# A change to a kernel

A Trainium2 kernel in raw Bass. Each change is traced through the code before it is run; then its result is given, and at the end why.

## The inputs

The reference program's inputs, by name, type and shape:

~~~text
x: float32 [8, 112, 512]
ctx_2048: float32 [8, 375, 512]
mask_BxS2_ik0: int32 [8, 375]
L0_xattn_ln1_w: float32 [512]
L0_xattn_ln1_b: float32 [512]
L0_xattn_ln2_w: float32 [512]
L0_xattn_ln2_b: float32 [512]
L0_xattn_maa_x: float32 [512]
L0_xattn_maa_w1: float32 [512, 160]
L0_xattn_maa_w2: float32 [5, 32, 512]
L0_xattn_maa_stack: float32 [5, 512]
L0_xattn_time_decay: float32 [512]
L0_xattn_decay_w1: float32 [512, 64]
L0_xattn_decay_w2: float32 [64, 512]
L0_xattn_faaaa: float32 [32, 16]
L0_xattn_Wr: float32 [512, 512]
L0_xattn_Wk: float32 [512, 512]
L0_xattn_Wv: float32 [512, 512]
L0_xattn_Wg: float32 [512, 512]
L0_xattn_Wo: float32 [512, 512]
L0_xattn_gn_w: float32 [512]
L0_xattn_gn_b: float32 [512]
L0_xattn_ffn_maa_k: float32 [512]
L0_xattn_ffn_maa_r: float32 [512]
L0_xattn_ffn_Wk: float32 [512, 512]
L0_xattn_ffn_Wr: float32 [512, 512]
L0_xattn_ffn_Wv: float32 [512, 512]
L1_xattn_ln1_scale: float32 [512]
L1_xattn_ln1_offset: float32 [512]
L1_xattn_wq1: float32 [512, 2048]
L1_xattn_bq1: float32 [2048]
L1_xattn_wk1: float32 [512, 2048]
L1_xattn_bk1: float32 [2048]
L1_xattn_wv1: float32 [512, 2048]
L1_xattn_bv1: float32 [2048]
L1_xattn_wo1: float32 [2048, 512]
L1_xattn_bo1: float32 [512]
L1_xattn_bias_k1: float32 [1, 1, 16, 128]
L1_xattn_bias_v1: float32 [1, 1, 16, 128]
L1_xattn_ln2_scale: float32 [512]
L1_xattn_ln2_offset: float32 [512]
L1_xattn_wq2: float32 [512, 2048]
L1_xattn_bq2: float32 [2048]
L1_xattn_wk2: float32 [512, 2048]
L1_xattn_bk2: float32 [2048]
L1_xattn_wv2: float32 [512, 2048]
L1_xattn_bv2: float32 [2048]
L1_xattn_wo2: float32 [2048, 512]
L1_xattn_bo2: float32 [512]
L1_xattn_bias_k2: float32 [1, 1, 16, 128]
L1_xattn_bias_v2: float32 [1, 1, 16, 128]
L1_xattn_ln_mlp_scale: float32 [512]
L1_xattn_ln_mlp_offset: float32 [512]
L1_xattn_w_fc1: float32 [512, 2048]
L1_xattn_b_fc1: float32 [2048]
L1_xattn_w_fc2: float32 [2048, 512]
L1_xattn_b_fc2: float32 [512]
L2_xattn_q_w: float32 [512, 512]
L2_xattn_q_b: float32 [512]
L2_xattn_kv_w: float32 [512, 1024]
L2_xattn_kv_b: float32 [1024]
L2_xattn_out_w: float32 [512, 512]
L2_xattn_out_b: float32 [512]
L2_xattn_postnorm_w: float32 [512]
L2_xattn_mlp_w1: float32 [512, 2048]
L2_xattn_mlp_b1: float32 [2048]
L2_xattn_mlp_w2: float32 [2048, 512]
L2_xattn_mlp_b2: float32 [512]
L3_xattn_w_q: float32 [512, 512]
L3_xattn_w_k: float32 [512, 512]
L3_xattn_w_v: float32 [512, 512]
L3_xattn_w_o: float32 [512, 512]
L3_xattn_alpha: float32 []
~~~

## The kernel

This version passes the check below. Parts that the changes do not touch are left out, as marked.

~~~python
from contextlib import ExitStack
import numpy as np
import concourse.bass as bass
from concourse import mybir
F32 = mybir.dt.float32
F32R = mybir.dt.float32r
I32 = mybir.dt.int32
ACT = mybir.ActivationFunctionType
ALU = mybir.AluOpType
AX = mybir.AxisListType
P = 128
B, T, D = 8, 112, 512
S = 375
SP = S + 1
C = D // P
NT = B * T
HALF = NT // 2
HB = B // 2
H0, S0 = 32, 16
HK, G = 4, 4
KTILES = [(0, 128), (128, 128), (256, SP - 256)]
KTILES2 = KTILES + [(SP, T)]
SK2 = SP + T
H2, D2 = 16, 32
GAP = -1.0e30
SCALE1 = 128.0 ** -0.5
SCALE2 = 1.0 / D2
SCALE3 = float(D) ** -0.5
VECTORS = [
    ("ln1_w", 4), ("ln1_b", 4), ("maa_x", 4), ("maa_0", 4), ("maa_1", 4), ("maa_2", 4), ("maa_3", 4),
    ("maa_4", 4), ("time_decay", 4), ("u", 4), ("gn_w", 4), ("gn_b", 4), ("ln2_w", 4), ("ln2_b", 4),
    ("ffn_maa_k", 4), ("ffn_maa_r", 4),
    ("a1_s", 4), ("a1_o", 4), ("a2_s", 4), ("a2_o", 4), ("am_s", 4), ("am_o", 4), ("post_w", 4),
    ("q2_b", 4), ("k2_b", 4), ("alpha", 1),
    ("bq1", 16), ("bk1", 16), ("bq2", 16), ("bk2", 16), ("bias_k1", 16), ("bias_k2", 16),
    ("b_fc1", 16), ("mlp_b1", 16),
]
VEC_AT, _n = {}, 0
for _name, _w in VECTORS:
    VEC_AT[_name] = (_n, _w)
    _n += _w
NVEC = _n
ROWS = ["bo1", "bo2", "b_fc2", "v2_b", "out_b", "mlp_b2"]
UNIQUE = (["k", "r", "v", "g", "o", "fr", "fk", "fv"]
          + [f"{w}{layer}_{g}" for layer in (1, 2) for g in range(G) for w in "qkvo"]
          + [f"m1{w}_{g}" for g in range(4) for w in "ab"]
# ... lines 47 to 49 left out
ORDER = ["k", "r", "v", "g", "o"] + UNIQUE
NSLOT = 4
def build(nc, x_in, ctx_in, ctxT_in, prev_in, s0_in, mask_in, w_in, vec_in, rows_in, bv_in,
# ... lines 53 to 55 left out
    def sem(name):
        return stack.enter_context(nc.semaphore(name))
    class Engine:
        def __init__(self, eng, name):
            self.eng, self.sem, self.count, self.seen = eng, sem(name), 0, {}
        def wait(self, *tokens):
            for token in tokens:
                if token is None:
                    continue
                if isinstance(token, list):
                    self.wait(*token)
                    continue
                s, n = token
                if self.seen.get(s.name, 0) < n:
                    self.eng.wait_ge(s, n)
                    self.seen[s.name] = n
        def done(self, instruction):
            self.count += 1
            instruction.then_inc(self.sem, 1)
            return (self.sem, self.count)
        def last(self):
            return (self.sem, self.count) if self.count else None
    pe = Engine(nc.tensor, "pe_done")
# ... lines 79 to 82 left out
    class Stream:
        def __init__(self, name):
            self.sem, self.count = sem(name), 0
        def start(self, dst, src, *after):
            sp.wait((self.sem, self.count) if self.count else None, *after)
            sp.eng.dma_start(dst, src).then_inc(self.sem, 16)
            self.count += 16
            return (self.sem, self.count)
    def sb(name, shape, dt=F32):
        return phase[-1].enter_context(nc.sbuf_tensor(name, shape, dt))
    def new_phase(keep=()):
        tokens = [e.last() for e in (pe, act, dve, pool)] + list(keep)
        for e in (pe, act, dve, pool, sp):
            e.wait(*tokens)
        if len(phase) > 1:
            phase.pop().close()
        phase.append(ExitStack())
        stack.enter_context(phase[-1])
    Wh = sb("W_hi", [P, NSLOT, C, D], F32R)
    Wl = sb("W_lo", [P, NSLOT, C, D], F32R)
    Wraw = sb("W_raw", [P, C, D])
    X = sb("residual", [T, B, D])
    Hh = sb("act_hi", [P, C, NT], F32R)
    Hl = sb("act_lo", [P, C, NT], F32R)
    vec = sb("vectors", [P, NVEC])
    ident = sb("ident", [P, P])
    stats = sb("stats", [T, 2, 6])
    mv = sb("mean_var", [T, 2, 2])
    rstd = sb("rstd", [T, 2, 2])
    minus_half = sb("minus_half", [T, 1])
    bank = [stack.enter_context(nc.psum_tensor(f"bank{i}", [P, 512], F32)) for i in range(8)]
    def V(name, i, n=P):
        return vec[0:n, VEC_AT[name][0] + i:VEC_AT[name][0] + i + 1]
    class Ring:
        def __init__(self, banks):
            self.banks, self.free, self.at = banks, {b: None for b in banks}, 0
        def take(self):
            i = self.banks[self.at % len(self.banks)]
            self.at += 1
            pe.wait(self.free[i])
            return i
    const = sem("const")
    n_const = 0
    for dst, src in ((vec[:], vec_in), (ident[:], ident_in), (X[:], x_in.rearrange("b t d -> t b d"))):
        nc.sync.dma_start(dst, src).then_inc(const, 16)
        n_const += 16
    constants = (const, n_const)
# ... lines 130 to 139 left out
    def stage_next_weight():
        n = w_state["staged"]
        if n < len(ORDER):
            w_state["loaded"] = w_stream.start(Wraw[:], w_in[UNIQUE.index(ORDER[n])], w_state["raw_free"])
            w_state["staged"] += 1
# ... lines 145 to 165 left out
    class Weight:
        def __init__(self, name):
            self.n = w_state["use"]
            assert ORDER[self.n] == name, (ORDER[self.n], name)
            w_state["use"] += 1
            self.slot = self.n % NSLOT
        def need(self):
            pe.wait(w_ready[self.n])
        def block(self, c, a, n):
            return Wh[:, self.slot, c, a:a + n], Wl[:, self.slot, c, a:a + n]
        def give_up(self):
            w_free[self.n] = [pe.last()]
            split_weights()
    stage_next_weight()
    split_weights()
    def mm3(dst, left, right, first, last):
        nc.tensor.matmul(dst, left[0], right[0], start=first, stop=False)
        nc.tensor.matmul(dst, left[0], right[1], start=False, stop=False)
        return nc.tensor.matmul(dst, left[1], right[0], start=False, stop=last)
    def split_psum(src, hi, lo, ready, free=(), bias=None):
        act.wait(ready, *free)
        if bias is None:
            t_hi = act.done(nc.scalar.copy(hi, src))
        else:
            t_hi = act.done(nc.scalar.activation(hi, src, ACT.Identity, bias=bias))
        dve.wait(ready, t_hi, *free)
        if bias is None:
            t_lo = dve.done(nc.vector.tensor_tensor(lo, src, hi.bitcast(F32), ALU.subtract))
        else:
            t_lo = dve.done(nc.vector.scalar_tensor_tensor(
                out=lo, in0=src, scalar=bias, in1=hi.bitcast(F32), op0=ALU.add, op1=ALU.subtract))
        return [t_hi, t_lo]
    def split_sbuf(src, hi, lo, ready, free=()):
        act.wait(ready, *free)
        t_hi = act.done(nc.scalar.copy(hi, src))
        pool.wait(ready, t_hi, *free)
        t_lo = pool.done(nc.gpsimd.tensor_tensor(lo, src, hi.bitcast(F32), ALU.subtract))
        return [t_hi, t_lo]
    def inverse_root(b, src, eps, ready):
        dve.wait(ready)
        t = dve.done(nc.vector.tensor_scalar(rstd[:, b % 2, 1:2], src, eps, None, ALU.add))
        pool.wait(t)
        return pool.done(nc.gpsimd.tensor_tensor(rstd[:, b % 2, 0:1], rstd[:, b % 2, 1:2],
                                                 minus_half[:], ALU.pow))
    def normalise(b, src, z, ready, z_free, eps=1e-5):
        dve.wait(ready)
        t = dve.done(nc.vector.bn_stats(stats[:, b % 2, :], src))
        dve.wait(t)
        t = dve.done(nc.vector.bn_aggr(mv[:, b % 2, :], stats[:, b % 2, :]))
        t = inverse_root(b, mv[:, b % 2, 1:2], eps, t)
        dve.wait(t, z_free)
        return dve.done(nc.vector.tensor_scalar(z, src, mv[:, b % 2, 0:1], rstd[:, b % 2, 0:1],
                                                ALU.subtract, ALU.mult))
    def turn(ring, z, ready):
        i = ring.take()
        pe.wait(ready)
        for c in range(C):
            m = nc.tensor.transpose(bank[i][:, c * T:(c + 1) * T], z[:, c * P:(c + 1) * P], ident[0:T, 0:T])
        return i, pe.done(m)
    def to_channel_major(ring, b, src, z, scale, offset, dst, ready, z_free, norm=True):
        t = normalise(b, src, z, ready, z_free) if norm else ready
        i, t_turn = turn(ring, z, t)
        act.wait(t_turn)
        ts = []
        for c in range(C):
            ts.append(act.done(nc.scalar.activation(dst(c), bank[i][:, c * T:(c + 1) * T], ACT.Identity,
                                                    scale=V(scale, c), bias=V(offset, c))))
        ring.free[i] = ts
        return ts, t_turn
    new_phase()
    ring = Ring(list(range(8)))
    Z = sb("z", [T, 2, D])
# ... lines 238 to 264 left out
    for dst, src in ((prev[:], prev_in), (s0[:], s0_in), (maa_w1[:], maa_w1_in), (maa_w2[:], maa_w2_in[0:P]),
                     (maa_w24[:], maa_w2_in[P:P + 32]), (dec_w1[:], dec_w1_in), (dec_w2[:], dec_w2_in),
                     (heads[:], heads_in), (place[:], place_in), (pick_in[:], pick_in_dram)):
        nc.sync.dma_start(dst, src).then_inc(c0, 16)
        n += 16
    for e in (pe, act, dve, pool):
# ... lines 271 to 280 left out
    def flat(ap):
        return ap.rearrange("p b t -> p (b t)")
    for half in range(2):
# ... lines 284 to 314 left out
        ring.free[i1] = ring.free[i2] = t_th
# ... lines 316 to 339 left out
        def project(weight, t_in):
            weight.need()
            for o in range(C):
                i = ring.take()
                for c in range(C):
                    pe.wait(t_in[c])
                    m = mm3(bank[i][:, 0:HALF], weight.block(c, o * P, P), (Xh[c], Xl[c]), c == 0, c == C - 1)
                yield o, i, pe.done(m)
            state["x_free"] = pe.last()
            weight.give_up()
# ... lines 350 to 357 left out
        ring.free[i] = t = act.done(nc.scalar.activation(thd[:], bank[i][0:64, 0:HALF], ACT.Tanh))
# ... lines 359 to 370 left out
        for j, name, dst, ts in ((0, "k", kT, t_k), (3, "r", rT, t_r)):
# ... lines 372 to 399 left out
        def sum_rows(o, d, s, t):
            j = yring[o % 2]
            pe.wait(t)
            if d == 0 and o >= 2:
                pe.wait(t_y[o % 2])
            yb_free[s] = t = pe.done(nc.tensor.matmul(
                bank[j][:, 0:HALF], place[:, S0 - 1 - d:S0 - 1 - d + P], flat(yb[:, s]),
                start=d == 0, stop=d == S0 - 1))
            if d == S0 - 1:
                dve.wait(t, t_att[o])
                t_y[o % 2] = t_att[o] = dve.done(nc.vector.tensor_tensor(
                    flat(att[:, o]), bank[j][:, 0:HALF], flat(att[:, o]), ALU.add))
        vring = Ring([i for i in range(8) if i not in yring])
        vring.free = {i: ring.free[i] for i in vring.banks}
# ... lines 414 to 439 left out
        ring.free[yring[0]] = ring.free[yring[1]] = [t_y[0], t_y[1]]
# ... lines 441 to 481 left out
        wo = Weight("o")
# ... lines 483 to 494 left out
    ring = Ring(list(range(8)))
    Z = sb("z1", [T, 2, D])
# ... lines 497 to 521 left out
        ts = {}
        for half in range(2):
# ... lines 524 to 545 left out
        ring.free[i] = t = act.done(nc.scalar.activation(rr[:, b, :], bank[i][0:T, :], ACT.Sigmoid))
# ... lines 547 to 552 left out
    for half in range(2):
# ... lines 554 to 579 left out
        ring.free[i] = t = dve.done(nc.vector.tensor_tensor(f_tmp[:, b % 2, :], bank[i][0:T, :], rr[:, b, :], ALU.mult))
# ... lines 581 to 584 left out
    Z = sb("z2", [T, 1, D])
    ctx_raw = sb("ctx_raw", [P, C, SP])
    cxh = sb("ctx_hi", [P, 2, C, SP], F32R)
    cxl = sb("ctx_lo", [P, 2, C, SP], F32R)
    qg = sb("q_group", [P, HK, NT])
    qh = sb("q_hi", [P, HK, T], F32R)
    ql = sb("q_lo", [P, HK, T], F32R)
    Kh = sb("K_hi", [P, HK, SP], F32R)
    Kl = sb("K_lo", [P, HK, SP], F32R)
    Vt = sb("V", [P, 3, D])
    Pm = sb("probs", [T, HK, SP])
    PT = sb("probs_T", [P, HK, 3, T])
# ... lines 597 to 599 left out
    mxs = sb("max", [T, HK])
    nb = sb("minus_max", [T, HK])
    ssum = sb("sum", [T, HK])
    rsum = sb("inv_sum", [T, HK])
# ... lines 604 to 607 left out
    def add_rows(name, ready):
        t_row = row_stream.start(row, rows_in[ROWS.index(name)], ready)
        dve.wait(t_row)
        return [dve.done(nc.vector.tensor_tensor(X[:, b, :], X[:, b, :], row, ALU.add)) for b in range(B)]
    def norm_all(ring, scale, offset, y, x_ready, h_free):
        t_h = [None] * B
        z_free = None
        y_free = [None, None]
        for b in range(B):
            s = b % 2
            act.wait(y_free[s])
            ts, z_free = to_channel_major(ring, b, X[:, b, :], Z[:, 0, :], scale, offset, lambda c: y[:, s, c, :],
                                          x_ready[b] if x_ready else None, z_free)
            cols = slice(b * T, (b + 1) * T)
            t_h[b] = y_free[s] = split_sbuf(y[:, s], Hh[:, :, cols], Hl[:, :, cols], ts, [h_free])
        return t_h
# ... lines 624 to 626 left out
    def load_ctx(n):
        if n < len(units):
            ctx_loaded[0] = ctx_stream.start(ctx_raw[:], ctxT_in[units[n][2]], ctx_raw_free[0])
    load_ctx(0)
    cx_free, cx_ready = [None, None], [None, None]
    def split_ctx(n):
        if n < len(units):
            s = n % 2
            ts = []
            for c in range(0, C, 2):
                ts += split_sbuf(ctx_raw[:, c:c + 2, :], cxh[:, s, c:c + 2, :], cxl[:, s, c:c + 2, :],
                                 ctx_loaded[0], [cx_free[s]])
            cx_ready[s] = ctx_raw_free[0] = ts
            load_ctx(n + 1)
# ... lines 641 to 644 left out
    free = {"K": None, "V": None, "P": None, "PT": None, "o": None, "q": None, "bv": None, "qg": None}
    def tail(u):
        t_p, t_vs, wo_block, b = u["t_p"], u["t_v"], u["wo"], u["b"]
        t_pt = []
        def transposes(h):
            i = work.take()
            pe.wait(t_p[h])
            for j, (k0, kn) in enumerate(KTILES):
                m = nc.tensor.transpose(bank[i][0:kn, j * T:(j + 1) * T], Pm[:, h, k0:k0 + kn], ident[0:T, 0:T])
            t = pe.done(m)
            e, f = (act, nc.scalar.copy) if h % 2 else (dve, nc.vector.tensor_copy)
            e.wait(t, free["PT"])
            work.free[i] = t2 = e.done(f(PT[:, h].rearrange("p j t -> p (j t)"), bank[i][:, 0:3 * T]))
            t_pt.append(t2)
            if h == HK - 1:
                free["P"] = t
        def values():
            i = work.take()
            pe.wait(t_pt, t_vs)
            for h in range(HK):
                for j, (k0, kn) in enumerate(KTILES):
                    m = nc.tensor.matmul(bank[i][:, h * T:(h + 1) * T], Vt[0:kn, j, h * P:(h + 1) * P],
                                         PT[0:kn, h, j, :], start=j == 0, stop=j == 2)
            t = pe.done(m)
            free["V"] = free["PT"] = t
            ts = split_psum(bank[i][:, 0:HK * T], oh[:].rearrange("p h t -> p (h t)"),
                            ol[:].rearrange("p h t -> p (h t)"), t, [free["o"]])
            work.free[i] = ts
            u["t_o"] = ts
        def outputs():
            i = work.take()
            wo_block.need()
            pe.wait(u["t_o"])
            for h in range(HK):
                m = mm3(bank[i][0:T, :], (oh[:, h, :], ol[:, h, :]), wo_block.block(h, 0, D), h == 0, h == HK - 1)
            free["o"] = t = pe.done(m)
            dve.wait(t, t_x[b])
            work.free[i] = t_x[b] = dve.done(nc.vector.tensor_tensor(X[:, b, :], bank[i][0:T, :], X[:, b, :], ALU.add))
            if b == B - 1:
                wo_block.give_up()
# ... lines 685 to 688 left out
    for layer in (1, 2):
# ... lines 690 to 694 left out
        t_h = norm_all(work, f"a{layer}_s", f"a{layer}_o", y, t_x, pe.last())
        t_x = add_rows(f"bo{layer}", [t_h[-1], pe.last()])
        free["qg"] = t_h
        for g in range(G):
# ... lines 699 to 705 left out
            for half in range(2):
                for h in range(HK):
                    cols = slice(half * HALF, (half + 1) * HALF)
                    i = work.take()
                    for c in range(C):
                        pe.wait(t_h[half * HB:half * HB + HB])
                        m = mm3(bank[i][:, 0:HALF], wq.block(c, h * P, P), (Hh[:, c, cols], Hl[:, c, cols]),
                                c == 0, c == C - 1)
# ... lines 714 to 722 left out
            for b in range(B):
# ... lines 724 to 766 left out
                if b == B - 1:
                    wv.give_up()
                pe.wait(t_qs, t_lk)
                t_e, t_m = [], []
                for h in range(HK):
                    pe.wait(t_ks[h], t_logit_free[h])
                    t = pe.done(mm3(bank[4 + h][0:T, 0:SP], (qh[:, h, :], ql[:, h, :]), (Kh[:, h, :], Kl[:, h, :]),
                                    True, True))
# ... lines 775 to 778 left out
                split_ctx(n_unit)
                dve.wait(t_m)
                t = dve.done(nc.vector.tensor_scalar(nb[:], mxs[:], -SCALE1, None, ALU.mult))
                act.wait(t, free["P"])
                for h in range(HK):
# ... lines 784 to 786 left out
                    t_e.append(t)
                dve.wait(t_e)
                t = dve.done(nc.vector.reciprocal(rsum[:], ssum[:]))
                pool.wait(t)
# ... lines 791 to 795 left out
    for f in last_tail:
        f()
    def mlp(tag, bias, func, t_h, t_x):
        Gf = sb(f"g_{tag}", [P, 2, HALF])
        Gh = sb(f"g_hi_{tag}", [P, C, NT], F32R)
# ... lines 801 to 804 left out
        for g in range(4):
# ... lines 806 to 809 left out
            for half in range(2):
                cols = slice(half * HALF, (half + 1) * HALF)
                pe.wait(t_h[half * HB:half * HB + HB])
                for o in range(C):
                    i = ring.take()
# ... lines 815 to 839 left out
    ring = Ring(list(range(8)))
    Z = sb("z3", [T, 1, D])
    row = Z[:, 0, :]
    y = sb("y3", [P, 2, C, T])
    t_h = norm_all(ring, "am_s", "am_o", y, None, None)
    t_x = add_rows("b_fc2", [t_h[-1], pe.last()])
    mlp("1", "b_fc1", ACT.Gelu, t_h, t_x)
    new_phase()
    ring = Ring([0, 1, 2, 3])
    ctx_raw = sb("ctx_raw2", [P, C, SP])
    cxh = sb("ctx_hi2", [P, 1, C, SP], F32R)
    cxl = sb("ctx_lo2", [P, 1, C, SP], F32R)
    q2 = sb("q2", [P, C, NT])
    qh = sb("q2_hi", [P, C, T], F32R)
    ql = sb("q2_lo", [P, C, T], F32R)
    Kh = sb("K2_hi", [P, C, SK2], F32R)
    Kl = sb("K2_lo", [P, C, SK2], F32R)
    Vt = sb("V2", [P, 4, D])
    Pm = sb("probs2", [T, 4, SK2])
    PT = sb("probs2_T", [P, 4, T])
    mask_i = sb("mask_int", [T, SP], I32)
    mask = sb("mask_bias", [T, SK2])
    v_row = sb("v2_bias", [P, D])
    o_row = sb("out_bias", [T, D])
    A = sb("attended", [T, D])
    mxs = sb("max2", [T, H2])
    nb = sb("minus_max2", [T, H2])
    ssum = sb("sum2", [T, H2])
    rsum = sb("inv_sum2", [T, H2])
    rows2 = sem("rows2")
    nc.sync.dma_start(v_row[0:T], rows_in[ROWS.index("v2_b")]).then_inc(rows2, 16)
    nc.sync.dma_start(v_row[T:P], rows_in[ROWS.index("v2_b")][0:P - T]).then_inc(rows2, 16)
    nc.sync.dma_start(o_row[:], rows_in[ROWS.index("out_b")]).then_inc(rows2, 16)
    t_rows2 = (rows2, 48)
    mask_stream = Stream("mask_loaded")
    ctx2_stream = Stream("ctx2_loaded")
    t_ctx = ctx2_stream.start(ctx_raw[:], ctxT_in[0])
    t_mask_in = mask_stream.start(mask_i[:], mask_in[0])
    t_mz = dve.done(nc.vector.memset(mask[:, SP:SK2], 0.0))
    t_h = []
    for b in range(B):
        i, t = turn(ring, X[:, b, :], None)
        cols = slice(b * T, (b + 1) * T)
        ts = split_psum(bank[i][:, 0:C * T].rearrange("p (c t) -> p c t", c=C), Hh[:, :, cols], Hl[:, :, cols], t)
        ring.free[i] = ts
        t_h.append(ts)
    w = Weight("p_q")
    w.need()
    t_q = []
    for half in range(2):
        cols = slice(half * HALF, (half + 1) * HALF)
        pe.wait(t_h[half * HB:half * HB + HB])
        for o in range(C):
            i = ring.take()
            for c in range(C):
                m = mm3(bank[i][:, 0:HALF], w.block(c, o * P, P), (Hh[:, c, cols], Hl[:, c, cols]), c == 0, c == C - 1)
            t = pe.done(m)
            act.wait(t)
            ring.free[i] = t = act.done(nc.scalar.activation(q2[:, o, cols], bank[i][:, 0:HALF], ACT.Identity,
                                                             bias=V("q2_b", o)))
            t_q.append(t)
    w.give_up()
    wk, wv, wo = Weight("p_k"), Weight("p_v"), Weight("p_o")
    cx_free = qf = kf = vf = pf = ptf = mf = af = None
    lf = [None] * 4
    t_h2 = []
    for b in range(B):
        cols = slice(b * T, (b + 1) * T)
        t_cx = []
        for c in range(0, C, 2):
            t_cx += split_sbuf(ctx_raw[:, c:c + 2], cxh[:, 0, c:c + 2], cxl[:, 0, c:c + 2], t_ctx, [cx_free])
        if b + 1 < B:
            t_ctx = ctx2_stream.start(ctx_raw[:], ctxT_in[b + 1], t_cx)
        t_qs = split_sbuf(q2[:, :, cols], qh[:], ql[:], t_q, [qf])
        dve.wait(t_mask_in, mf)
        t_mask = dve.done(nc.vector.tensor_scalar(mask[:, 0:SP], mask_i[:], 0.0, GAP, ALU.is_equal, ALU.mult))
        if b + 1 < B:
            t_mask_in = mask_stream.start(mask_i[:], mask_in[b + 1], t_mask)
        wk.need()
        pe.wait(t_cx, t_h[b])
        t_ks = []
        for o in range(C):
            i = ring.take()
            for c in range(C):
                mm3(bank[i][:, 0:SP], wk.block(c, o * P, P), (cxh[:, 0, c, :], cxl[:, 0, c, :]), c == 0, c == C - 1)
            for c in range(C):
                m = nc.tensor.matmul(bank[i][:, SP:SK2], Wh[:, wk.slot, c, o * P:(o + 1) * P], Hh[:, c, cols], start=False, stop=False, skip_group_check=True)
                m = nc.tensor.matmul(bank[i][:, SP:SK2], Wh[:, wk.slot, c, o * P:(o + 1) * P], Hl[:, c, cols], start=False, stop=False, skip_group_check=True)
                m = nc.tensor.matmul(bank[i][:, SP:SK2], Wl[:, wk.slot, c, o * P:(o + 1) * P], Hh[:, c, cols], start=False, stop=c == C - 1, skip_group_check=True)
            t = pe.done(m)
            ts = split_psum(bank[i][:, 0:SK2], Kh[:, o, :], Kl[:, o, :], t, [kf], bias=V("k2_b", o))
            ring.free[i] = ts
            t_ks.append(ts)
        wv.need()
        t_vs = []
        for j, (k0, kn) in enumerate(KTILES2):
            i = ring.take()
            for c in range(C):
                left = ((cxh[:, 0, c, k0:k0 + kn], cxl[:, 0, c, k0:k0 + kn]) if j < 3 else (Hh[:, c, cols], Hl[:, c, cols]))
                m = mm3(bank[i][0:kn, :], left, wv.block(c, 0, D), c == 0, c == C - 1)
            t = pe.done(m)
            dve.wait(t, t_rows2, vf)
            ring.free[i] = t = dve.done(nc.vector.tensor_tensor(Vt[0:kn, j, :], bank[i][0:kn, :], v_row[0:kn, :], ALU.add))
            t_vs.append(t)
        cx_free = pe.last()
        o_bank = ring.take()
        pe.wait(t_qs)
        pv_last = None
        for o in range(C):
            pe.wait(t_ks[o])
            t_m = []
            for k in range(4):
                pe.wait(lf[k])
                rows = slice(32 * k, 32 * k + 32)
                t = pe.done(mm3(bank[4 + k][0:T, 0:SK2], (qh[rows, o, :], ql[rows, o, :]), (Kh[rows, o, :], Kl[rows, o, :]),
                                True, True))
                dve.wait(t, t_mask, t_mz, pf)
                t = dve.done(nc.vector.tensor_tensor(Pm[:, k, :], bank[4 + k][0:T, 0:SK2], mask[:], ALU.add))
                lf[k] = t
                dve.wait(t)
                t_m.append(dve.done(nc.vector.tensor_reduce(mxs[:, 4 * o + k:4 * o + k + 1], Pm[:, k, :], AX.X, ALU.max)))
            dve.wait(t_m)
            t = dve.done(nc.vector.tensor_scalar(nb[:, 4 * o:4 * o + 4], mxs[:, 4 * o:4 * o + 4], -SCALE2, None, ALU.mult))
            act.wait(t, af)
            for k in range(4):
                h = 4 * o + k
                t_e = act.done(nc.scalar.activation(Pm[:, k, :], Pm[:, k, :], ACT.Exp, bias=nb[:, h:h + 1],
                                                    scale=SCALE2, accum_out=ssum[:, h:h + 1]))
                i = ring.take()
                if i == o_bank:
                    i = ring.take()
                pe.wait(t_e)
                for j, (k0, kn) in enumerate(KTILES2):
                    m = nc.tensor.transpose(bank[i][0:kn, j * T:(j + 1) * T], Pm[:, k, k0:k0 + kn], ident[0:T, 0:T])
                pf = t = pe.done(m)
                dve.wait(t, ptf)
                ring.free[i] = t = dve.done(nc.vector.tensor_copy(PT[:].rearrange("p j t -> p (j t)"), bank[i][:, 0:4 * T]))
                pe.wait(t, t_vs)
                for j, (k0, kn) in enumerate(KTILES2):
                    m = nc.tensor.matmul(bank[o_bank][0:T, h * D2:(h + 1) * D2], PT[0:kn, j, :],
                                         Vt[0:kn, j, h * D2:(h + 1) * D2], start=j == 0, stop=j == 3)
                ptf = pv_last = pe.done(m)
            t_exp = act.last()
        qf = kf = vf = pv_last
        mf = dve.last()
        dve.wait(t_exp, pv_last)
        t = dve.done(nc.vector.reciprocal(rsum[:], ssum[:]))
        dve.wait(t)
        af = ring.free[o_bank] = t = dve.done(nc.vector.tensor_tensor(
            A[:].rearrange("q (h d) -> q h d", h=H2), bank[o_bank][0:T, :].rearrange("q (h d) -> q h d", h=H2),
            rsum[:].unsqueeze(2).broadcast_to([T, H2, D2]), ALU.mult))
        i, t = turn(ring, A[:], t)
        ts = split_psum(bank[i][:, 0:C * T].rearrange("p (c t) -> p c t", c=C), qh[:], ql[:], t, [qf])
        ring.free[i] = ts
        wo.need()
        i = ring.take()
        pe.wait(ts)
        for c in range(C):
            m = mm3(bank[i][0:T, :], (qh[:, c, :], ql[:, c, :]), wo.block(c, 0, D), c == 0, c == C - 1)
        qf = t = pe.done(m)
        dve.wait(t, t_rows2)
        ring.free[i] = t = dve.done(nc.vector.tensor_tensor(A[:], bank[i][0:T, :], o_row[:], ALU.add))
        dve.wait(t)
        t = dve.done(nc.vector.tensor_tensor(A[:], A[:], X[:, b, :], ALU.add))
# ... lines 1004 to 1009 left out
                                                    in1=mv[:, b % 2, 1:2], op0=ALU.mult, op1=ALU.add))
        t = inverse_root(b, mv[:, b % 2, 1:2], 1e-6, t)
        dve.wait(t)
        t = dve.done(nc.vector.tensor_scalar(A[:], A[:], rstd[:, b % 2, 0:1], None, ALU.mult))
        i, t = turn(ring, A[:], t)
        af = t
        ts = []
        act.wait(t)
        for c in range(C):
            act.wait(None)
            ts.append(act.done(nc.scalar.activation(q2[:, c, cols], bank[i][:, c * T:(c + 1) * T], ACT.Copy,
                                                    scale=V("post_w", c))))
        ring.free[i] = ts
        t_h2.append(split_sbuf(q2[:, :, cols], Hh[:, :, cols], Hl[:, :, cols], ts, [pv_last]))
    wk.give_up()
    wv.give_up()
    wo.give_up()
    new_phase()
    ring = Ring(list(range(8)))
    Z = sb("z4", [T, 1, D])
# ... lines 1030 to 1033 left out
    ring = Ring([0, 1, 2, 3, 4, 5, 6, 7])
    ctx_raw = sb("ctx_raw3", [P, C, SP])
    cxh = sb("ctx_hi3", [P, 1, C, SP], F32R)
    cxl = sb("ctx_lo3", [P, 1, C, SP], F32R)
# ... lines 1038 to 1042 left out
    Pm = sb("probs3", [T, 2, SP])
    PT = sb("probs3_T", [P, 3, T])
    A = sb("attended3", [T, D])
    mxs = sb("max3", [T, B])
    nb = sb("minus_max3", [T, B])
    ssum = sb("sum3", [T, B])
    rsum = sb("inv_sum3", [T, B])
    O = sb("out_tile", [T, 2, D])
# ... lines 1051 to 1053 left out
    t_ctx = ctx3_stream.start(ctx_raw[:], ctxT_in[0])
    def load_rows(b, after):
        nonlocal n_rows3
        sp.wait((rows3, n_rows3) if n_rows3 else None, after)
        sp.eng.dma_start(ctx_n[:, 0:2, :], ctx_in[b, 0:2 * P].rearrange("(j p) d -> p j d", p=P)).then_inc(rows3, 16)
        sp.eng.dma_start(ctx_n[0:S - 2 * P, 2, :], ctx_in[b, 2 * P:S]).then_inc(rows3, 16)
        n_rows3 += 32
        return (rows3, n_rows3)
    t_rows = load_rows(0, None)
    t_h = []
    for b in range(B):
        i, t = turn(ring, X[:, b, :], None)
        cols = slice(b * T, (b + 1) * T)
        ts = split_psum(bank[i][:, 0:C * T].rearrange("p (c t) -> p c t", c=C), Hh[:, :, cols], Hl[:, :, cols], t)
        ring.free[i] = ts
        t_h.append(ts)
    def project3(name, src, dst, ready, free=()):
        w = Weight(name)
        w.need()
        out_t = []
        for half in range(2):
            cols = slice(half * HALF, (half + 1) * HALF)
            pe.wait(ready[half])
            ts_half = []
            for o in range(C):
# ... lines 1079 to 1090 left out
    t_q = project3("e_q", Hs, Qs, [t_h[0:HB], t_h[HB:B]])
    t_qk = project3("e_k", Qs, Rs, t_q)
    h_free = pe.last()
    cx_free = pt_free = cn_free = a_free = None
    p_free = [None, None]
    t_pc = []
    for b in range(B):
        cols = slice(b * T, (b + 1) * T)
        t_cx = []
# ... lines 1100 to 1103 left out
        i = ring.take()
        pe.wait(t_cx, t_qk[b // HB])
        for c in range(C):
            m = mm3(bank[i][0:T, 0:SP], (Rh[:, c, cols], Rl[:, c, cols]), (cxh[:, 0, c, :], cxl[:, 0, c, :]), c == 0, c == C - 1)
        cx_free = t = pe.done(m)
# ... lines 1109 to 1114 left out
        ring.free[i] = t = act.done(nc.scalar.activation(Pm[:, s, 0:S], bank[i][0:T, 0:S], ACT.Exp, bias=nb[:, b:b + 1],
                                                         scale=SCALE3, accum_out=ssum[:, b:b + 1]))
# ... lines 1117 to 1120 left out
        for j, (k0, kn) in enumerate(KTILES):
# ... lines 1122 to 1125 left out
        ring.free[i] = t = dve.done(nc.vector.tensor_copy(PT[:].rearrange("p j t -> p (j t)"), bank[i][:, 0:3 * T]))
        i = ring.take()
        pe.wait(t, t_rows)
        for j, (k0, kn) in enumerate(KTILES):
# ... lines 1130 to 1135 left out
        ring.free[i] = t = dve.done(nc.vector.tensor_scalar(A[:], bank[i][0:T, :], rsum[:, b:b + 1], None, ALU.mult))
        i, t = turn(ring, A[:], t)
        a_free = t
        ts = split_psum(bank[i][:, 0:C * T].rearrange("p (c t) -> p c t", c=C), Hh[:, :, cols], Hl[:, :, cols], t, [h_free])
        ring.free[i] = ts
# ... lines 1141 to 1147 left out
    for b in range(B):
# ... lines 1149 to 1154 left out
        s = b % 2
        dve.wait(t, (out_sems[s], stored[s]) if stored[s] else None)
        ring.free[i] = t = dve.done(nc.vector.scalar_tensor_tensor(
            out=O[:, s, :], in0=bank[i][0:T, :], scalar=V("alpha", 0, T), in1=X[:, b, :], op0=ALU.mult, op1=ALU.add))
# ... lines 1159 to 1167 left out
def _chunked(w):
    return np.ascontiguousarray(w.reshape(C, P, w.shape[1]).transpose(1, 0, 2))
def kernel(**inputs):
# ... lines 1171 to 1174 left out
    l1 = {k[9:]: v for k, v in i.items() if k.startswith("L1_")}
    l2 = {k[9:]: v for k, v in i.items() if k.startswith("L2_")}
    l3 = {k[9:]: v for k, v in i.items() if k.startswith("L3_")}
# ... lines 1178 to 1183 left out
    mask = np.zeros((B, SP), i["mask_BxS2_ik0"].dtype)
    mask[:, :S] = i["mask_BxS2_ik0"]
    mask = np.repeat(mask[:, None, :], T, 1)
# ... lines 1187 to 1191 left out
        at = slice(g * D, (g + 1) * D)
# ... lines 1193 to 1199 left out
    vectors = {"ln1_w": l0["ln1_w"], "ln1_b": l0["ln1_b"], "maa_x": l0["maa_x"], "time_decay": l0["time_decay"],
               "u": l0["faaaa"].reshape(-1), "gn_w": l0["gn_w"], "gn_b": l0["gn_b"], "ln2_w": l0["ln2_w"],
               "ln2_b": l0["ln2_b"], "ffn_maa_k": l0["ffn_maa_k"], "ffn_maa_r": l0["ffn_maa_r"],
               "a1_s": l1["ln1_scale"], "a1_o": l1["ln1_offset"], "a2_s": l1["ln2_scale"], "a2_o": l1["ln2_offset"],
               "am_s": l1["ln_mlp_scale"], "am_o": l1["ln_mlp_offset"], "post_w": l2["postnorm_w"],
               "q2_b": l2["q_b"], "k2_b": l2["kv_b"][0::2], "alpha": np.repeat(l3["alpha"].reshape(1), P),
               "bq1": l1["bq1"], "bk1": l1["bk1"], "bq2": l1["bq2"], "bk2": l1["bk2"],
               "bias_k1": l1["bias_k1"].reshape(-1), "bias_k2": l1["bias_k2"].reshape(-1),
               "b_fc1": l1["b_fc1"], "mlp_b1": l2["mlp_b1"]}
    for j in range(5):
        vectors[f"maa_{j}"] = l0["maa_stack"][j]
    vec = np.ascontiguousarray(np.concatenate([vectors[n].reshape(w, P) for n, w in VECTORS]).T)
    rows = {"bo1": l1["bo1"], "bo2": l1["bo2"], "b_fc2": l1["b_fc2"], "v2_b": l2["kv_b"][1::2],
            "out_b": l2["out_b"], "mlp_b2": l2["mlp_b2"]}
    rows = np.stack([np.repeat(rows[n][None], T, 0) for n in ROWS])
    bv = []
# ... lines 1216 to 1222 left out
    ident = np.eye(P, dtype=np.float32)
# ... lines 1224 to 1233 left out
    for name, a in arrays.items():
        a = np.ascontiguousarray(a)
        feeds[f"in_{name}"] = a
        args.append(nc.dram_tensor(f"in_{name}", a.shape, mybir.dt.from_np(a.dtype), kind="ExternalInput").ap())
    args.append(nc.dram_tensor("out_y", (B, T, D), F32, kind="ExternalOutput").ap())
# ... lines 1239 to 1242 left out
~~~

## The check

Each version is built for the chip and then run in the instruction-level simulator with its race detector on. The run must end, and the outputs must be finite and agree with the reference within bounds. A version can fail by a data race, a semaphore race, a deadlock, NaN or inf, wrong values, a read of memory that it has not written, or a refusal by the build. The simulator fills memory that was never written with NaN and refuses most reads of bytes that still belong to an earlier tile.

## Change 1, to the kernel above

~~~diff
--- before.py
+++ after.py
@@ -31,7 +31,7 @@
     ("maa_4", 4), ("time_decay", 4), ("u", 4), ("gn_w", 4), ("gn_b", 4), ("ln2_w", 4), ("ln2_b", 4),
     ("ffn_maa_k", 4), ("ffn_maa_r", 4),
     ("a1_s", 4), ("a1_o", 4), ("a2_s", 4), ("a2_o", 4), ("am_s", 4), ("am_o", 4), ("post_w", 4),
-    ("q2_b", 4), ("k2_b", 4), ("alpha", 1),
+    ("q2_b", 4), ("k2_b", 4), ("v2_b", 4), ("alpha", 1),
     ("bq1", 16), ("bk1", 16), ("bq2", 16), ("bk2", 16), ("bias_k1", 16), ("bias_k2", 16),
     ("b_fc1", 16), ("mlp_b1", 16),
 ]
@@ -40,7 +40,7 @@
     VEC_AT[_name] = (_n, _w)
     _n += _w
 NVEC = _n
-ROWS = ["bo1", "bo2", "b_fc2", "v2_b", "out_b", "mlp_b2"]
+ROWS = ["bo1", "bo2", "b_fc2", "out_b", "mlp_b2"]
 UNIQUE = (["k", "r", "v", "g", "o", "fr", "fk", "fv"]
           + [f"{w}{layer}_{g}" for layer in (1, 2) for g in range(G) for w in "qkvo"]
           + [f"m1{w}_{g}" for g in range(4) for w in "ab"]
@@ -847,30 +847,27 @@
     new_phase()
     ring = Ring([0, 1, 2, 3])
     ctx_raw = sb("ctx_raw2", [P, C, SP])
-    cxh = sb("ctx_hi2", [P, 1, C, SP], F32R)
-    cxl = sb("ctx_lo2", [P, 1, C, SP], F32R)
     q2 = sb("q2", [P, C, NT])
     qh = sb("q2_hi", [P, C, T], F32R)
     ql = sb("q2_lo", [P, C, T], F32R)
+    Kl_f = sb("K2_latents", [P, C, HALF])
     Kh = sb("K2_hi", [P, C, SK2], F32R)
     Kl = sb("K2_lo", [P, C, SK2], F32R)
-    Vt = sb("V2", [P, 4, D])
+    Vt = sb("V2", [P, 2, 4, D])
     Pm = sb("probs2", [T, 4, SK2])
-    PT = sb("probs2_T", [P, 4, T])
+    NPT = 3
+    PT = sb("probs2_T", [P, NPT, 4, T])
     mask_i = sb("mask_int", [T, SP], I32)
     mask = sb("mask_bias", [T, SK2])
-    v_row = sb("v2_bias", [P, D])
     o_row = sb("out_bias", [T, D])
     A = sb("attended", [T, D])
     mxs = sb("max2", [T, H2])
     nb = sb("minus_max2", [T, H2])
-    ssum = sb("sum2", [T, H2])
+    ssum = sb("sum2", [T, 2, H2])
     rsum = sb("inv_sum2", [T, H2])
     rows2 = sem("rows2")
-    nc.sync.dma_start(v_row[0:T], rows_in[ROWS.index("v2_b")]).then_inc(rows2, 16)
-    nc.sync.dma_start(v_row[T:P], rows_in[ROWS.index("v2_b")][0:P - T]).then_inc(rows2, 16)
     nc.sync.dma_start(o_row[:], rows_in[ROWS.index("out_b")]).then_inc(rows2, 16)
-    t_rows2 = (rows2, 48)
+    t_rows2 = (rows2, 16)
     mask_stream = Stream("mask_loaded")
     ctx2_stream = Stream("ctx2_loaded")
     t_ctx = ctx2_stream.start(ctx_raw[:], ctxT_in[0])
@@ -883,121 +880,171 @@
         ts = split_psum(bank[i][:, 0:C * T].rearrange("p (c t) -> p c t", c=C), Hh[:, :, cols], Hl[:, :, cols], t)
         ring.free[i] = ts
         t_h.append(ts)
-    w = Weight("p_q")
-    w.need()
-    t_q = []
-    for half in range(2):
+    def project2(weight, half, bias, dst, free):
         cols = slice(half * HALF, (half + 1) * HALF)
         pe.wait(t_h[half * HB:half * HB + HB])
+        ts = []
         for o in range(C):
             i = ring.take()
             for c in range(C):
-                m = mm3(bank[i][:, 0:HALF], w.block(c, o * P, P), (Hh[:, c, cols], Hl[:, c, cols]), c == 0, c == C - 1)
+                m = mm3(bank[i][:, 0:HALF], weight.block(c, o * P, P), (Hh[:, c, cols], Hl[:, c, cols]), c == 0, c == C - 1)
             t = pe.done(m)
-            act.wait(t)
-            ring.free[i] = t = act.done(nc.scalar.activation(q2[:, o, cols], bank[i][:, 0:HALF], ACT.Identity,
-                                                             bias=V("q2_b", o)))
-            t_q.append(t)
-    w.give_up()
+            act.wait(t, free)
+            ring.free[i] = t = act.done(nc.scalar.activation(dst(o), bank[i][:, 0:HALF], ACT.Identity, bias=V(bias, o)))
+            ts.append(t)
+        return ts
+    wq = Weight("p_q")
+    wq.need()
+    t_q = []
+    for half in range(2):
+        t_q += project2(wq, half, "q2_b", lambda o: q2[:, o, half * HALF:(half + 1) * HALF], None)
+    cxh, cxl = Wh[:, wq.slot, :, 0:SP], Wl[:, wq.slot, :, 0:SP]
+    cx_free = pe.last()
     wk, wv, wo = Weight("p_k"), Weight("p_v"), Weight("p_o")
-    cx_free = qf = kf = vf = pf = ptf = mf = af = None
-    lf = [None] * 4
+    wk.need()
+    wv.need()
+    logits_read = [None] * 4
+    key_read = [None] * C
+    value_read = [None, None]
+    prob_read = [None] * 4
+    pt_read = [None] * NPT
+    t_klat_split = t_cx = t_qs = None
+    t_klat = []
+    t_ks = [None] * C
+    t_vs = {}
+    t_mask = None
     t_h2 = []
-    for b in range(B):
-        cols = slice(b * T, (b + 1) * T)
+    a_read = None
+    n_head = 0
+    def split_context(b):
+        nonlocal t_cx, t_ctx
         t_cx = []
         for c in range(0, C, 2):
-            t_cx += split_sbuf(ctx_raw[:, c:c + 2], cxh[:, 0, c:c + 2], cxl[:, 0, c:c + 2], t_ctx, [cx_free])
+            t_cx += split_sbuf(ctx_raw[:, c:c + 2], cxh[:, c:c + 2], cxl[:, c:c + 2], t_ctx, [cx_free])
         if b + 1 < B:
             t_ctx = ctx2_stream.start(ctx_raw[:], ctxT_in[b + 1], t_cx)
-        t_qs = split_sbuf(q2[:, :, cols], qh[:], ql[:], t_q, [qf])
-        dve.wait(t_mask_in, mf)
+    def keys(b, o):
+        i = ring.take()
+        pe.wait(t_cx)
+        for c in range(C):
+            m = mm3(bank[i][:, 0:SP], wk.block(c, o * P, P), (cxh[:, c, :], cxl[:, c, :]), c == 0, c == C - 1)
+        t = pe.done(m)
+        ring.free[i] = t_ks[o] = split_psum(bank[i][:, 0:SP], Kh[:, o, 0:SP], Kl[:, o, 0:SP], t, [key_read[o]],
+                                            bias=V("k2_b", o))
+    def latent_keys(b):
+        nonlocal t_klat, t_klat_split
+        if b % HB == 0:
+            t_klat = project2(wk, b // HB, "k2_b", lambda o: Kl_f[:, o, :], t_klat_split)
+        k = b % HB
+        t_klat_split = split_sbuf(Kl_f[:, :, k * T:(k + 1) * T], Kh[:, :, SP:SK2], Kl[:, :, SP:SK2], t_klat, key_read)
+    def values(b, j):
+        nonlocal cx_free
+        k0, kn = KTILES2[j]
+        cols = slice(b * T, (b + 1) * T)
+        i = ring.take()
+        pe.wait(t_cx, t_h[b])
+        for c in range(C):
+            left = (cxh[:, c, k0:k0 + kn], cxl[:, c, k0:k0 + kn]) if j < 3 else (Hh[:, c, cols], Hl[:, c, cols])
+            m = mm3(bank[i][0:kn, :], left, wv.block(c, 0, D), c == 0, c == C - 1)
+        cx_free = t = pe.done(m)
+        e, f = (act, nc.scalar.copy) if j % 2 else (dve, nc.vector.tensor_copy)
+        e.wait(t, value_read[b % 2])
+        ring.free[i] = t_vs[b % 2, j] = e.done(f(Vt[0:kn, b % 2, j, :], bank[i][0:kn, :]))
+    def queries(b):
+        nonlocal t_qs, t_mask, t_mask_in
+        t_qs = split_sbuf(q2[:, :, b * T:(b + 1) * T], qh[:], ql[:], t_q, key_read)
+        dve.wait(t_mask_in, logits_read)
         t_mask = dve.done(nc.vector.tensor_scalar(mask[:, 0:SP], mask_i[:], 0.0, GAP, ALU.is_equal, ALU.mult))
         if b + 1 < B:
             t_mask_in = mask_stream.start(mask_i[:], mask_in[b + 1], t_mask)
-        wk.need()
-        pe.wait(t_cx, t_h[b])
-        t_ks = []
-        for o in range(C):
+    t_e = [None] * 4
+    def logits(b, o):
+        pe.wait(t_qs, t_ks[o], t_klat_split)
+        t_m = []
+        for k in range(4):
+            rows = slice(32 * k, 32 * k + 32)
+            pe.wait(logits_read[k])
+            t = pe.done(mm3(bank[4 + k][0:T, 0:SK2], (qh[rows, o, :], ql[rows, o, :]), (Kh[rows, o, :], Kl[rows, o, :]),
+                            True, True))
+            dve.wait(t, t_mask, t_mz, prob_read[k])
+            logits_read[k] = t = dve.done(nc.vector.tensor_tensor_reduce(
+                out=Pm[:, k, :], in0=bank[4 + k][0:T, 0:SK2], in1=mask[:], scale=1.0, scalar=-3.0e38,
+                op0=ALU.add, op1=ALU.max, accum_out=mxs[:, 4 * o + k:4 * o + k + 1]))
+            t_m.append(t)
+        key_read[o] = pe.last()
+        dve.wait(t_m)
+        t = dve.done(nc.vector.tensor_scalar(nb[:, 4 * o:4 * o + 4], mxs[:, 4 * o:4 * o + 4], -SCALE2, None, ALU.mult))
+        act.wait(t)
+        for k in range(4):
+            h = 4 * o + k
+            t_e[k] = act.done(nc.scalar.activation(Pm[:, k, :], Pm[:, k, :], ACT.Exp, bias=nb[:, h:h + 1],
+                                                   scale=SCALE2, accum_out=ssum[:, b % 2, h:h + 1]))
+    o_bank = {}
+    def block(b, o):
+        nonlocal n_head
+        later = []
+        def transposes(k):
+            nonlocal n_head
+            s = n_head % NPT
+            n_head += 1
             i = ring.take()
-            for c in range(C):
-                mm3(bank[i][:, 0:SP], wk.block(c, o * P, P), (cxh[:, 0, c, :], cxl[:, 0, c, :]), c == 0, c == C - 1)
-            for c in range(C):
-                m = nc.tensor.matmul(bank[i][:, SP:SK2], Wh[:, wk.slot, c, o * P:(o + 1) * P], Hh[:, c, cols], start=False, stop=False, skip_group_check=True)
-                m = nc.tensor.matmul(bank[i][:, SP:SK2], Wh[:, wk.slot, c, o * P:(o + 1) * P], Hl[:, c, cols], start=False, stop=False, skip_group_check=True)
-                m = nc.tensor.matmul(bank[i][:, SP:SK2], Wl[:, wk.slot, c, o * P:(o + 1) * P], Hh[:, c, cols], start=False, stop=c == C - 1, skip_group_check=True)
-            t = pe.done(m)
-            ts = split_psum(bank[i][:, 0:SK2], Kh[:, o, :], Kl[:, o, :], t, [kf], bias=V("k2_b", o))
-            ring.free[i] = ts
-            t_ks.append(ts)
-        wv.need()
-        t_vs = []
-        for j, (k0, kn) in enumerate(KTILES2):
-            i = ring.take()
-            for c in range(C):
-                left = ((cxh[:, 0, c, k0:k0 + kn], cxl[:, 0, c, k0:k0 + kn]) if j < 3 else (Hh[:, c, cols], Hl[:, c, cols]))
-                m = mm3(bank[i][0:kn, :], left, wv.block(c, 0, D), c == 0, c == C - 1)
-            t = pe.done(m)
-            dve.wait(t, t_rows2, vf)
-            ring.free[i] = t = dve.done(nc.vector.tensor_tensor(Vt[0:kn, j, :], bank[i][0:kn, :], v_row[0:kn, :], ALU.add))
-            t_vs.append(t)
-        cx_free = pe.last()
-        o_bank = ring.take()
-        pe.wait(t_qs)
-        pv_last = None
-        for o in range(C):
-            pe.wait(t_ks[o])
-            t_m = []
-            for k in range(4):
-                pe.wait(lf[k])
-                rows = slice(32 * k, 32 * k + 32)
-                t = pe.done(mm3(bank[4 + k][0:T, 0:SK2], (qh[rows, o, :], ql[rows, o, :]), (Kh[rows, o, :], Kl[rows, o, :]),
-                                True, True))
-                dve.wait(t, t_mask, t_mz, pf)
-                t = dve.done(nc.vector.tensor_tensor(Pm[:, k, :], bank[4 + k][0:T, 0:SK2], mask[:], ALU.add))
-                lf[k] = t
-                dve.wait(t)
-                t_m.append(dve.done(nc.vector.tensor_reduce(mxs[:, 4 * o + k:4 * o + k + 1], Pm[:, k, :], AX.X, ALU.max)))
-            dve.wait(t_m)
-            t = dve.done(nc.vector.tensor_scalar(nb[:, 4 * o:4 * o + 4], mxs[:, 4 * o:4 * o + 4], -SCALE2, None, ALU.mult))
-            act.wait(t, af)
-            for k in range(4):
-                h = 4 * o + k
-                t_e = act.done(nc.scalar.activation(Pm[:, k, :], Pm[:, k, :], ACT.Exp, bias=nb[:, h:h + 1],
-                                                    scale=SCALE2, accum_out=ssum[:, h:h + 1]))
-                i = ring.take()
-                if i == o_bank:
-                    i = ring.take()
-                pe.wait(t_e)
-                for j, (k0, kn) in enumerate(KTILES2):
-                    m = nc.tensor.transpose(bank[i][0:kn, j * T:(j + 1) * T], Pm[:, k, k0:k0 + kn], ident[0:T, 0:T])
-                pf = t = pe.done(m)
-                dve.wait(t, ptf)
-                ring.free[i] = t = dve.done(nc.vector.tensor_copy(PT[:].rearrange("p j t -> p (j t)"), bank[i][:, 0:4 * T]))
-                pe.wait(t, t_vs)
-                for j, (k0, kn) in enumerate(KTILES2):
-                    m = nc.tensor.matmul(bank[o_bank][0:T, h * D2:(h + 1) * D2], PT[0:kn, j, :],
-                                         Vt[0:kn, j, h * D2:(h + 1) * D2], start=j == 0, stop=j == 3)
-                ptf = pv_last = pe.done(m)
-            t_exp = act.last()
-        qf = kf = vf = pv_last
-        mf = dve.last()
-        dve.wait(t_exp, pv_last)
-        t = dve.done(nc.vector.reciprocal(rsum[:], ssum[:]))
+            pe.wait(t_e[k])
+            for j, (k0, kn) in enumerate(KTILES2):
+                m = nc.tensor.transpose(bank[i][0:kn, j * T:(j + 1) * T], Pm[:, k, k0:k0 + kn], ident[0:T, 0:T])
+            prob_read[k] = t = pe.done(m)
+            act.wait(t, pt_read[s])
+            ring.free[i] = t = act.done(nc.scalar.copy(PT[:, s].rearrange("p j t -> p (j t)"), bank[i][:, 0:4 * T]))
+            later.append((k, s, t))
+        def product():
+            k, s, t = later.pop(0)
+            h = 4 * o + k
+            pe.wait(t, [t_vs[b % 2, j] for j in range(4)])
+            for j, (k0, kn) in enumerate(KTILES2):
+                m = nc.tensor.matmul(bank[o_bank[b]][0:T, h * D2:(h + 1) * D2], PT[0:kn, s, j, :],
+                                     Vt[0:kn, b % 2, j, h * D2:(h + 1) * D2], start=j == 0, stop=j == 3)
+            pt_read[s] = value_read[b % 2] = pe.done(m)
+        if o == 0:
+            o_bank[b] = ring.take()
+            ring.banks = [i for i in ring.banks if i != o_bank[b]]
+        transposes(0)
+        transposes(1)
+        for k in range(2, 4):
+            transposes(k)
+            product()
+        product()
+        product()
+    def divide(b):
+        i = o_bank[b]
+        dve.wait(act.last(), value_read[b % 2], a_read)
+        t = dve.done(nc.vector.reciprocal(rsum[:], ssum[:, b % 2, :]))
         dve.wait(t)
-        af = ring.free[o_bank] = t = dve.done(nc.vector.tensor_tensor(
-            A[:].rearrange("q (h d) -> q h d", h=H2), bank[o_bank][0:T, :].rearrange("q (h d) -> q h d", h=H2),
+        t = dve.done(nc.vector.tensor_tensor(
+            A[:].rearrange("q (h d) -> q h d", h=H2), bank[i][0:T, :].rearrange("q (h d) -> q h d", h=H2),
             rsum[:].unsqueeze(2).broadcast_to([T, H2, D2]), ALU.mult))
-        i, t = turn(ring, A[:], t)
-        ts = split_psum(bank[i][:, 0:C * T].rearrange("p (c t) -> p c t", c=C), qh[:], ql[:], t, [qf])
+        ring.free[i] = t
+        ring.banks = ring.banks + [i]
+        return t
+    late = {}
+    def turn_attended(b):
+        cols = slice(b * T, (b + 1) * T)
+        i, t = turn(ring, A[:], late["A"])
+        ts = []
+        for c in range(C):
+            at = slice(b * T, (b + 1) * T)
+            ts += split_psum(bank[i][:, c * T:(c + 1) * T], Hh[:, c, at], Hl[:, c, at], t, [value_proj[b]],
+                             bias=V("v2_b", c))
         ring.free[i] = ts
+        late["AT"], late["A_turned"] = ts, t
+    def project_out(b):
+        nonlocal a_read
+        cols = slice(b * T, (b + 1) * T)
         wo.need()
         i = ring.take()
-        pe.wait(ts)
-        for c in range(C):
-            m = mm3(bank[i][0:T, :], (qh[:, c, :], ql[:, c, :]), wo.block(c, 0, D), c == 0, c == C - 1)
-        qf = t = pe.done(m)
-        dve.wait(t, t_rows2)
+        pe.wait(late["AT"])
+        for c in range(C):
+            m = mm3(bank[i][0:T, :], (Hh[:, c, cols], Hl[:, c, cols]), wo.block(c, 0, D), c == 0, c == C - 1)
+        late["AT_read"] = t = pe.done(m)
+        dve.wait(t, t_rows2, late["A_turned"])
         ring.free[i] = t = dve.done(nc.vector.tensor_tensor(A[:], bank[i][0:T, :], o_row[:], ALU.add))
         dve.wait(t)
         t = dve.done(nc.vector.tensor_tensor(A[:], A[:], X[:, b, :], ALU.add))
@@ -1010,17 +1057,69 @@
                                                     in1=mv[:, b % 2, 1:2], op0=ALU.mult, op1=ALU.add))
         t = inverse_root(b, mv[:, b % 2, 1:2], 1e-6, t)
         dve.wait(t)
-        t = dve.done(nc.vector.tensor_scalar(A[:], A[:], rstd[:, b % 2, 0:1], None, ALU.mult))
-        i, t = turn(ring, A[:], t)
-        af = t
+        late["A"] = dve.done(nc.vector.tensor_scalar(A[:], A[:], rstd[:, b % 2, 0:1], None, ALU.mult))
+    def turn_normed(b):
+        nonlocal a_read
+        cols = slice(b * T, (b + 1) * T)
+        i, t = turn(ring, A[:], late["A"])
+        a_read = t
         ts = []
         act.wait(t)
         for c in range(C):
-            act.wait(None)
             ts.append(act.done(nc.scalar.activation(q2[:, c, cols], bank[i][:, c * T:(c + 1) * T], ACT.Copy,
                                                     scale=V("post_w", c))))
         ring.free[i] = ts
-        t_h2.append(split_sbuf(q2[:, :, cols], Hh[:, :, cols], Hl[:, :, cols], ts, [pv_last]))
+        t_h2.append(split_sbuf(q2[:, :, cols], Hh[:, :, cols], Hl[:, :, cols], ts, [late["AT_read"]]))
+    value_proj = {}
+    split_context(0)
+    latent_keys(0)
+    for o in range(C):
+        keys(0, o)
+    for j in range(4):
+        values(0, j)
+    value_proj[0] = pe.last()
+    queries(0)
+    for b in range(B):
+        n, p = b + 1, b - 1
+        nxt, prv = n < B, p >= 0
+        if nxt:
+            split_context(n)
+        if prv:
+            late["A"] = divide(p)
+        logits(b, 0)
+        if prv:
+            turn_attended(p)
+        if nxt:
+            values(n, 0)
+            values(n, 1)
+        block(b, 0)
+        logits(b, 1)
+        if prv:
+            project_out(p)
+        if nxt:
+            keys(n, 0)
+            values(n, 2)
+        block(b, 1)
+        logits(b, 2)
+        if nxt:
+            keys(n, 1)
+            values(n, 3)
+            value_proj[n] = pe.last()
+        if prv:
+            turn_normed(p)
+        block(b, 2)
+        logits(b, 3)
+        if nxt:
+            keys(n, 2)
+            latent_keys(n)
+            keys(n, 3)
+            queries(n)
+        block(b, 3)
+    late["A"] = divide(B - 1)
+    turn_attended(B - 1)
+    project_out(B - 1)
+    turn_normed(B - 1)
+    wq.give_up()
     wk.give_up()
     wv.give_up()
     wo.give_up()
@@ -1202,14 +1301,14 @@
                "ln2_b": l0["ln2_b"], "ffn_maa_k": l0["ffn_maa_k"], "ffn_maa_r": l0["ffn_maa_r"],
                "a1_s": l1["ln1_scale"], "a1_o": l1["ln1_offset"], "a2_s": l1["ln2_scale"], "a2_o": l1["ln2_offset"],
                "am_s": l1["ln_mlp_scale"], "am_o": l1["ln_mlp_offset"], "post_w": l2["postnorm_w"],
-               "q2_b": l2["q_b"], "k2_b": l2["kv_b"][0::2], "alpha": np.repeat(l3["alpha"].reshape(1), P),
+               "q2_b": l2["q_b"], "k2_b": l2["kv_b"][0::2], "v2_b": l2["kv_b"][1::2], "alpha": np.repeat(l3["alpha"].reshape(1), P),
                "bq1": l1["bq1"], "bk1": l1["bk1"], "bq2": l1["bq2"], "bk2": l1["bk2"],
                "bias_k1": l1["bias_k1"].reshape(-1), "bias_k2": l1["bias_k2"].reshape(-1),
                "b_fc1": l1["b_fc1"], "mlp_b1": l2["mlp_b1"]}
     for j in range(5):
         vectors[f"maa_{j}"] = l0["maa_stack"][j]
     vec = np.ascontiguousarray(np.concatenate([vectors[n].reshape(w, P) for n, w in VECTORS]).T)
-    rows = {"bo1": l1["bo1"], "bo2": l1["bo2"], "b_fc2": l1["b_fc2"], "v2_b": l2["kv_b"][1::2],
+    rows = {"bo1": l1["bo1"], "bo2": l1["bo2"], "b_fc2": l1["b_fc2"],
             "out_b": l2["out_b"], "mlp_b2": l2["mlp_b2"]}
     rows = np.stack([np.repeat(rows[n][None], T, 0) for n in ROWS])
     bv = []
~~~

### Trace

1. The hunks in order.
- `VECTORS` gains `("v2_b", 4)`, `ROWS` loses `"v2_b"`, and the host dictionaries follow.
- Allocations: `cxh`, `cxl` and `v_row` go. `Kl_f` is new, `Vt` gets two slots, `PT` three, `ssum` two. `t_rows2` becomes 16.
- `project2` replaces the query loop. `cxh` and `cxl` become views of `Wh`/`Wl` in `wq.slot`, and `wq.give_up()` moves to the end.
- `keys`, `latent_keys`, `values`, `queries`, `logits`, `block`, `divide`, `turn_attended`, `project_out` and `turn_normed` replace the batch loop. A schedule overlaps batch b with n=b+1 and p=b-1. `ring` holds banks 0-3; logits use banks 4-7.

2. Vectors and rows. `kv_b[1::2].reshape(4, P)` puts channel c*128+p at column c. `turn` chunk c of `A` holds the same channels. Softmax weights sum to 1, so adding the value bias after the division is equal to adding it to `Vt`. One DMA increments `rows2` by 16, which matches `(rows2, 16)`.

3. Space. Persistent bytes per partition: 65536 for W, 8192 raw, 16384 X, 28672 for H, 932 vectors, 512 ident, 84 small, or 120312. Phase: 6016+14336+3584+7168+15616+16384+7808+5376+1504+1952+4096+320 = 84160. The sum is 204472 against about 212992 (224 less 16 KiB, as the Trainium skill's SBUF page counts). About 8 KiB remain for small tensors in left-out lines.

4. Does `split_context(n)` overwrite context that keys still read? In trip b=0: `values(1,3)` sets `cx_free`, then `keys(1,2)` and `keys(1,3)` read `cxh` without updating it. Trip 1 calls `split_context(2)` with the older token. However `keys(1,3)` ends in `split_psum`, whose `act.wait(ready, *free)` holds ScalarE for that key matmul before its later copies. Pool follows through `t_hi`. The order exists transitively. For n=0, `cx_free = pe.last()` follows every read of `wq`.

5. Weights. All four slots are held by p_q, p_k, p_v, p_o. Earlier layers hold several weights at once, so early `need()` calls fit. `split_weights` is left out, so nothing more is drawn from it. The late `wq.give_up()` records a PE token after all context reads.

6. Keys. `keys(n,0)` follows `logits(b,1)` and waits `key_read[0]` from `logits(b,0)`. `keys(n,3)` and `latent_keys(n)` follow `logits(b,3)`, so all four `key_read` entries are current. At n=4, `project2` rewrites `Kl_f` after `t_klat_split` of batch 3. It reads `Hh` columns 448-895 in trip 3, while `turn_attended` has reached only batch 2. `turn_attended(4)` comes in trip 5 and waits for a later PE token.

7. Values and probabilities. `Vt` slot n%2 waits `value_read[n%2]`, the last product of batch p. `Pm[:, k]` waits `prob_read[k]`, issued in the preceding block. `PT` slots for heads 0-3 are 0,1,2,0; the fourth waits for product 0, already issued. Head 4 takes slot 1, whose product is issued too. The wide `PT` copy reads partitions 120-127, but the eight opening `turn` calls filled columns 0-447 of banks 0-3, so no byte is unwritten.

8. `ssum`, `nb`, mask. `divide(p)` waits `act.last()` and the final product. `logits(p+2)` writes that `ssum` slot only after a DVE token later than the reciprocal. `nb` is rewritten after `prob_read`, which follows the exponentials. `queries(n)` waits `logits_read` before rewriting `mask`. The fused `tensor_tensor_reduce` has one PSUM input, as the PSUM page requires, and its order by `t_m` protects `mxs`.

9. Ring. `block(b,0)` removes `o_bank[b]`; `divide(b)` restores it in the next trip, after `ring.free[i] = t`. Every other take sets `free` before another take. Each wait names work already issued, so no cycle appears.

10. `turn_attended`. The turn puts four transposes in one bank, chunks at columns 0, 112, 224, 336. Then `for c in range(C):` runs `split_psum(bank[i][:, c * T:(c + 1) * T], ...)`. For c=0 ScalarE reads columns 0-111; VectorE waits `t_hi` and reads the same columns for `lo`. For c=1 ScalarE executes `act.wait(ready, *free)` with `ready` = the turn's token and `free` = `[value_proj[b]]`, both already satisfied. Does anything make it wait for VectorE's c=0 instruction? The returned `t_lo` goes only into `ts`, used after the loop in `ring.free[i] = ts`. ScalarE's read of columns 112-223 therefore runs unordered against VectorE's read of columns 0-111, in the same bank and all four quadrants. The middle trip c=2 against c=1 repeats it; the last is c=3 against c=2.

11. Is that a hazard although both are reads of disjoint columns? The PSUM page says so: ScalarE-read with VectorE-read in one bank and quadrant raises a collision, disjoint columns included, and the readers mostly get wrong data. The old code called `split_psum` once for the full span, where `dve.wait(ready, t_hi, *free)` ordered the only two accesses. `keys` still has that form. In `values` a single engine reads each bank.

12. Remaining places. `project_out` waits `late["A_turned"]` before overwriting `A`, and `divide` waits `a_read`. `turn_normed` waits `late["AT_read"]` before rewriting `Hh`, and the VectorE residue precedes that PE read.

13. Weighing. Buffers, tokens, shapes and arithmetic hold. The fault is the unordered pair of ScalarE and VectorE accesses to one PSUM bank in `turn_attended`, first met for batch 0 in trip b=1, with the timing making overlap likely. Doubt remains because both accesses are reads, which a detector may let through. The forecast is a bank conflict reported as a data race.

Verdict before the run: it fails with a data race (chance of passing: 42 in 100).

### Result

The version failed with a data race.

~~~text
PsumBankConflict: PSUM bank conflict (core 0): DVE READ(bank1) and the earlier Activation READ(bank1) both use PSUM bank 1, partitions 0-31, and nothing orders them: the earlier instruction is Activation instruction #1565 and engine DVE is only synchronized with Activation instructions through #1562.
Prior Instruction I-25505 : ACT Activation out=[dt.float32r@act_hi_set+2688:[[3584, 128], [1, 112]]] in=[dt.float32@bank1_set+336:[[512, 128], [1, 112]], dt.float32@vectors_set+103:[[233, 128], [1, 1]], 1, 0] func=ActivationFunctionType.Identity  update:S[act_done]++1
Current Instruction I-25498 : DVE TensorScalarPtr wait:S[act_done]>=1562 out=[dt.float32r@act_lo_set:[[3584, 128], [1, 112]]] in=[dt.float32@bank1_set:[[512, 128], [1, 112]], dt.float32@vectors_set+100:[[233, 128], [1, 1]], dt.float32@act_hi_set:[[3584, 128], [1, 112]]] op0=AluOpType.add reverse0=False op1=AluOpType.subtract reverse1=False apply_transpose=False is_tensor_scalar_addr=False is_scalar_tensor_tensor=True is_tensor_tensor_scan=False negate_second_output=False  update:S[dve_done]++1
~~~

## Trying a fix

Step 10 found this fault. VectorE's read at `bank1` offset 0 (vectors+100) is chunk 0, synchronized through Activation #1562; ScalarE's #1565 at offset 336 (vectors+103) is chunk 3. A repair must order all ScalarE reads before the first VectorE read, as this loop alone lacks.

~~~diff
--- before.py
+++ after.py
@@ -1030,8 +1030,13 @@
         i, t = turn(ring, A[:], late["A"])
         ts = []
-        for c in range(C):
-            at = slice(b * T, (b + 1) * T)
-            ts += split_psum(bank[i][:, c * T:(c + 1) * T], Hh[:, c, at], Hl[:, c, at], t, [value_proj[b]],
-                             bias=V("v2_b", c))
+        act.wait(t, value_proj[b])
+        for c in range(C):
+            ts.append(act.done(nc.scalar.activation(Hh[:, c, cols], bank[i][:, c * T:(c + 1) * T], ACT.Identity,
+                                                    bias=V("v2_b", c))))
+        dve.wait(t, ts, value_proj[b])
+        for c in range(C):
+            ts.append(dve.done(nc.vector.scalar_tensor_tensor(
+                out=Hl[:, c, cols], in0=bank[i][:, c * T:(c + 1) * T], scalar=V("v2_b", c),
+                in1=Hh[:, c, cols].bitcast(F32), op0=ALU.add, op1=ALU.subtract)))
         ring.free[i] = ts
         late["AT"], late["A_turned"] = ts, t
~~~

VectorE now waits for all four ScalarE tokens before its first read, and `ring.free[i]` holds all eight tokens, so the next PE write follows both engines. Shapes, bias and arithmetic stay the same, and no tile grows. The new wait names work already issued, so no cycle arises. The main risk is a later fault in the overlapped schedule that this early conflict hid, likely in the reuse of context, keys or the borrowed weight slot. Chance of passing: 83 in 100.

The patched version passed the check.

The run confirms that holding VectorE's four reads behind ScalarE's four cures the conflict, and the check found no later fault behind it; the patched version was not run on a chip. "must order all ScalarE reads before the first VectorE read" is too strong: ScalarE waiting for VectorE's read after each chunk would also serve. The patch gives up `split_psum` here. The overlapped schedule stays.

## Why change 1 failed

The rule is on the Trainium skill's PSUM page and in the message: two engines may not touch one bank in the same quadrant at once, two reads and disjoint columns included. Before the change one `split_psum` call covered the whole span, so its `dve.wait(ready, t_hi, *free)` ordered the only two reads. A chip would be harmed too: the page measures an error and mostly wrong data when such reads overlap.

The trace in hindsight. Steps 10 and 11 decided it. Step 10 listed neighbouring chunks, while the message pairs chunk 3 with chunk 0; it is the same missing wait.

Step 7 is incomplete in "reads partitions 120-127": those are the rows that the 120-row tile leaves unwritten, but the last tile has 112 rows, so there they are 112-127; the opening turns still cover them. Step 9 is false in "`divide(b)` restores it in the next trip" for the last batch, which is restored after the loop.

The space sum of step 3 recounts to 204472. Step 13's doubt whether the detector lets two reads through is settled: it does not. Step 5 left `split_weights` open; the patched version passed with the late `wq.give_up()` unchanged.

To carry over. When one `split_psum` over a bank becomes a loop over its columns, check that ScalarE's next read waits for VectorE's previous one, or that all of ScalarE's reads come first; the waits inside `split_psum` alone leave reads of different chunks of one bank unordered.
